# Second attention stage: the per-batch work on PE, ACT, DVE and Pool put into a deeper software-pipelined order, with the Pool waits re-counted

A Trainium2 kernel in raw Bass, reviewed for correctness before it was run.

## The reference

~~~python
import numpy as np
import jax
import jax.numpy as jnp
def _softmax(x, axis=-1):
    return jax.nn.softmax(x, axis=axis)
def _gelu(x):
    return jax.nn.gelu(x, approximate=True)
def _silu(x):
    return jax.nn.silu(x)
def _sigmoid(x):
    return jax.nn.sigmoid(x)
def _layernorm(x, axis=-1, eps=1e-05):
    m = jnp.mean(x, axis=axis, keepdims=True)
    v = jnp.var(x, axis=axis, keepdims=True)
    return (x - m) / jnp.sqrt(v + eps)
def _scatter_add(tgt, idx, src, axis=0):
    return tgt.at[idx].add(src)
def _segment_sum(src, seg, n):
    return jax.ops.segment_sum(src, seg, n)
kernel_name = 'mk_vit_tower_cls_d1_tok_img1024_r4_c0a0ec'
def setup_inputs(seed: int=0):
    np.random.seed(seed)
    _w = jnp.asarray
    def _rec_inputs():
        import jax
        import jax.numpy as jnp
        _rk = jax.random.key(seed)
        x = -0.00040386 + 0.999972 * jax.random.normal(jax.random.fold_in(_rk, 1), (128, 3, 64, 64), jnp.float32)
        cls_tok = 0.02 * jax.random.normal(jax.random.fold_in(_rk, 5), (1, 1, 256), jnp.float32)
        return (x, cls_tok)
    x, cls_tok = _rec_inputs()
    def _L0_tok_setup():
        import math
        import jax, jax.numpy as jnp
        import numpy as np
        PATCH = 16
        HIDDEN = 256
        IMG = 64
        GRID = IMG // PATCH
        N_TOK = GRID * GRID
        PDIM = 3 * PATCH * PATCH
        def make_pos_emb(n: int, d: int) -> jnp.ndarray:
            pos = jnp.arange(n, dtype=jnp.float32)[:, None]
            div = jnp.exp(jnp.arange(0, d, 2, dtype=jnp.float32) * (-math.log(10000.0) / d))
            pe = jnp.zeros((n, d), dtype=jnp.float32)
            pe = pe.at[:, 0::2].set(jnp.sin(pos * div))
            pe = pe.at[:, 1::2].set(jnp.cos(pos * div[:d // 2]))
            return pe
        key = jax.random.key(seed)
        k_img, k_w, k_b = jax.random.split(key, 3)
        img = jax.random.normal(k_img, (64, 3, IMG, IMG), dtype=jnp.float32)
        bound = 1.0 / math.sqrt(PDIM)
        W = jax.random.uniform(k_w, (HIDDEN, PDIM), minval=-bound, maxval=bound, dtype=jnp.float32)
        b = jax.random.uniform(k_b, (HIDDEN,), minval=-bound, maxval=bound, dtype=jnp.float32)
        pos_emb = make_pos_emb(N_TOK, HIDDEN)
        return {'img': img, 'W': W, 'b': b, 'pos_emb': pos_emb}
    _L0_tok_all = _L0_tok_setup()
    _L0_tok_in = {k: v for k, v in _L0_tok_all.items() if k in ('W', 'b', 'pos_emb')}
    del _L0_tok_all
    def _L0_attn_setup():
        import jax, jax.numpy as jnp
        import numpy as np
        DIM = 256
        NH = 16
        HD = DIM // NH
        DROPE = 16
        MAXSEQ = 512
        LAT = 64
        BATCH = 2
        SEQ = 512
        def _rope_freqs(max_seq, head_dim):
            inv = 1.0 / 10000.0 ** (jnp.arange(0, head_dim, 2, dtype=jnp.float32) / head_dim)
            ang = jnp.arange(max_seq, dtype=jnp.float32)[:, None] * inv[None, :]
            return (jnp.cos(ang), jnp.sin(ang))
        def _apply_decoupled_rope(x, cosf, sinf, d_rope):
            b, d1, d2, hd = x.shape
            half = d_rope // 2
            xr = x[..., :d_rope].astype(jnp.float32).reshape(b, d1, d2, half, 2)
            xa, xb = (xr[..., 0], xr[..., 1])
            c = cosf[:d1, :half][None, :, None, :]
            s = sinf[:d1, :half][None, :, None, :]
            rot = jnp.stack([xa * c - xb * s, xa * s + xb * c], axis=-1)
            rot = rot.reshape(b, d1, d2, d_rope)
            return jnp.concatenate([rot, x[..., d_rope:]], axis=-1)
        key = jax.random.key(seed)
        ks = jax.random.split(key, 8)
        def w(k, o, i):
            return jax.random.normal(k, (o, i), jnp.float32) / np.sqrt(i).astype(np.float32)
        return {'x': jax.random.normal(ks[0], (BATCH, SEQ, DIM), jnp.float32), 'wq': w(ks[1], NH * HD, DIM), 'wk_a': w(ks[2], LAT, DIM), 'wk_b': w(ks[3], NH * HD, LAT), 'wv_a': w(ks[4], LAT, DIM), 'wv_b': w(ks[5], NH * HD, LAT), 'wo': w(ks[6], DIM, NH * HD)}
    _L0_attn_all = _L0_attn_setup()
    _L0_attn_in = {k: v for k, v in _L0_attn_all.items() if k in ('wq', 'wk_a', 'wk_b', 'wv_a', 'wv_b', 'wo')}
    del _L0_attn_all
    def _L0_ffn_setup():
        import jax, jax.numpy as jnp
        import numpy as np
        N_HEAD = 16
        N_ACTIVE = 4
        D_MODEL = 256
        D_ATTN = 64
        B = 4
        S = 512
        key = jax.random.key(seed)
        ks = jax.random.split(key, 6)
        sc = 1.0 / np.sqrt(D_MODEL).astype(np.float32)
        return {'x': jax.random.normal(ks[0], (B, S, D_MODEL), jnp.float32), 'Wq': jax.random.normal(ks[1], (D_MODEL, N_HEAD * D_ATTN), jnp.float32) * sc, 'bq': jnp.zeros((N_HEAD * D_ATTN,), jnp.float32), 'Wk': jax.random.normal(ks[2], (D_MODEL, N_HEAD * D_ATTN), jnp.float32) * sc, 'bk': jnp.zeros((N_HEAD * D_ATTN,), jnp.float32), 'Wv': jax.random.normal(ks[3], (D_MODEL, N_HEAD * D_ATTN), jnp.float32) * sc, 'bv': jnp.zeros((N_HEAD * D_ATTN,), jnp.float32), 'Wr': jax.random.normal(ks[4], (D_MODEL, N_HEAD), jnp.float32) * sc, 'br': jnp.zeros((N_HEAD,), jnp.float32), 'Wo': jax.random.normal(ks[5], (N_ACTIVE * D_ATTN, D_MODEL), jnp.float32) * (1.0 / np.sqrt(N_ACTIVE * D_ATTN).astype(np.float32)), 'bo': jnp.zeros((D_MODEL,), jnp.float32)}
    _L0_ffn_all = _L0_ffn_setup()
    _L0_ffn_in = {k: v for k, v in _L0_ffn_all.items() if k in ('Wq', 'bq', 'Wk', 'bk', 'Wv', 'bv', 'Wr', 'br', 'Wo', 'bo')}
    del _L0_ffn_all
    return {'x': x, 'cls_tok': cls_tok, 'L0_tok_W': _L0_tok_in['W'], 'L0_tok_b': _L0_tok_in['b'], 'L0_tok_pos_emb': _L0_tok_in['pos_emb'], 'L0_attn_wq': _L0_attn_in['wq'], 'L0_attn_wk_a': _L0_attn_in['wk_a'], 'L0_attn_wk_b': _L0_attn_in['wk_b'], 'L0_attn_wv_a': _L0_attn_in['wv_a'], 'L0_attn_wv_b': _L0_attn_in['wv_b'], 'L0_attn_wo': _L0_attn_in['wo'], 'L0_ffn_Wq': _L0_ffn_in['Wq'], 'L0_ffn_bq': _L0_ffn_in['bq'], 'L0_ffn_Wk': _L0_ffn_in['Wk'], 'L0_ffn_bk': _L0_ffn_in['bk'], 'L0_ffn_Wv': _L0_ffn_in['Wv'], 'L0_ffn_bv': _L0_ffn_in['bv'], 'L0_ffn_Wr': _L0_ffn_in['Wr'], 'L0_ffn_br': _L0_ffn_in['br'], 'L0_ffn_Wo': _L0_ffn_in['Wo'], 'L0_ffn_bo': _L0_ffn_in['bo']}
def reference(x, cls_tok, L0_tok_W, L0_tok_b, L0_tok_pos_emb, L0_attn_wq, L0_attn_wk_a, L0_attn_wk_b, L0_attn_wv_a, L0_attn_wv_b, L0_attn_wo, L0_ffn_Wq, L0_ffn_bq, L0_ffn_Wk, L0_ffn_bk, L0_ffn_Wv, L0_ffn_bv, L0_ffn_Wr, L0_ffn_br, L0_ffn_Wo, L0_ffn_bo):
    import jax
    import jax.numpy as jnp
    def _L0_tok_ref(img, W, b, pos_emb):
        import math
        import jax, jax.numpy as jnp
        import numpy as np
        PATCH = 16
        HIDDEN = 256
        IMG = 64
        GRID = IMG // PATCH
        N_TOK = GRID * GRID
        PDIM = 3 * PATCH * PATCH
        def make_pos_emb(n: int, d: int) -> jnp.ndarray:
            pos = jnp.arange(n, dtype=jnp.float32)[:, None]
            div = jnp.exp(jnp.arange(0, d, 2, dtype=jnp.float32) * (-math.log(10000.0) / d))
            pe = jnp.zeros((n, d), dtype=jnp.float32)
            pe = pe.at[:, 0::2].set(jnp.sin(pos * div))
            pe = pe.at[:, 1::2].set(jnp.cos(pos * div[:d // 2]))
            return pe
        B, C, H, Wd = img.shape
        p = PATCH
        gh, gw = (H // p, Wd // p)
        x = img.reshape(B, C, gh, p, gw, p)
        x = jnp.transpose(x, (0, 2, 4, 1, 3, 5))
        x = x.reshape(B, gh * gw, C * p * p)
        z = jnp.einsum('bnd,hd->bnh', x, W) + b
        return z + pos_emb[None, :, :]
    def _L0_attn_ref(x, wq, wk_a, wk_b, wv_a, wv_b, wo):
        import jax, jax.numpy as jnp
        import numpy as np
        DIM = 256
        NH = 16
        HD = DIM // NH
        DROPE = 16
        MAXSEQ = 512
        LAT = 64
        BATCH = 2
        SEQ = 512
        def _rope_freqs(max_seq, head_dim):
            inv = 1.0 / 10000.0 ** (jnp.arange(0, head_dim, 2, dtype=jnp.float32) / head_dim)
            ang = jnp.arange(max_seq, dtype=jnp.float32)[:, None] * inv[None, :]
            return (jnp.cos(ang), jnp.sin(ang))
        def _apply_decoupled_rope(x, cosf, sinf, d_rope):
            b, d1, d2, hd = x.shape
            half = d_rope // 2
            xr = x[..., :d_rope].astype(jnp.float32).reshape(b, d1, d2, half, 2)
            xa, xb = (xr[..., 0], xr[..., 1])
            c = cosf[:d1, :half][None, :, None, :]
            s = sinf[:d1, :half][None, :, None, :]
            rot = jnp.stack([xa * c - xb * s, xa * s + xb * c], axis=-1)
            rot = rot.reshape(b, d1, d2, d_rope)
            return jnp.concatenate([rot, x[..., d_rope:]], axis=-1)
        b, s, _ = x.shape
        q = (x @ wq.T).reshape(b, s, NH, HD).transpose(0, 2, 1, 3)
        k = (x @ wk_a.T @ wk_b.T).reshape(b, s, NH, HD).transpose(0, 2, 1, 3)
        v = (x @ wv_a.T @ wv_b.T).reshape(b, s, NH, HD).transpose(0, 2, 1, 3)
        cosf, sinf = _rope_freqs(MAXSEQ, HD)
        q = _apply_decoupled_rope(q, cosf, sinf, DROPE)
        k = _apply_decoupled_rope(k, cosf, sinf, DROPE)
        scores = jnp.einsum('bhqd,bhkd->bhqk', q, k) / np.float32(np.sqrt(HD))
        attn = jax.nn.softmax(scores, axis=-1)
        out = jnp.einsum('bhqk,bhkd->bhqd', attn, v)
        out = out.transpose(0, 2, 1, 3).reshape(b, s, NH * HD)
        return out @ wo.T
    def _L0_ffn_ref(x, Wq, bq, Wk, bk, Wv, bv, Wr, br, Wo, bo):
        import jax, jax.numpy as jnp
        import numpy as np
        N_HEAD = 16
        N_ACTIVE = 4
        D_MODEL = 256
        D_ATTN = 64
        B = 4
        S = 512
        b, s, _ = x.shape
        dist = jax.nn.softmax(jnp.mean(x @ Wr + br, axis=1), axis=-1)
        _, idx = jax.lax.top_k(dist, N_ACTIVE)
        idx = jnp.sort(idx, axis=-1)
        def proj(W, bias):
            return (x @ W + bias).reshape(b, s, N_HEAD, D_ATTN).transpose(0, 2, 1, 3)
        Q = proj(Wq, bq)
        K = proj(Wk, bk)
        V = proj(Wv, bv)
        gather = lambda t: jnp.take_along_axis(t, idx[:, :, None, None], axis=1)
        Qs, Ks, Vs = (gather(Q), gather(K), gather(V))
        scale = 1.0 / jnp.sqrt(jnp.asarray(D_ATTN, x.dtype))
        score = jax.nn.softmax(jnp.einsum('bhqd,bhkd->bhqk', Qs, Ks) * scale, axis=-1)
        O = jnp.einsum('bhqk,bhkd->bhqd', score, Vs)
        O = O.transpose(0, 2, 1, 3).reshape(b, s, N_ACTIVE * D_ATTN)
        return O @ Wo + bo
    h = _L0_tok_ref(x, L0_tok_W, L0_tok_b, L0_tok_pos_emb)
    h = jnp.concatenate([jnp.broadcast_to(cls_tok, (h.shape[0], 1, h.shape[2])), h], axis=1)
    h = h + _L0_attn_ref(_layernorm(h, axis=-1), L0_attn_wq, L0_attn_wk_a, L0_attn_wk_b, L0_attn_wv_a, L0_attn_wv_b, L0_attn_wo)
    h = h + _L0_ffn_ref(_layernorm(h, axis=-1), L0_ffn_Wq, L0_ffn_bq, L0_ffn_Wk, L0_ffn_bk, L0_ffn_Wv, L0_ffn_bv, L0_ffn_Wr, L0_ffn_br, L0_ffn_Wo, L0_ffn_bo)
    return h
_drawn_inputs = setup_inputs
def setup_inputs(seed=0):
    import zlib
    import numpy as np
    out = dict(_drawn_inputs(seed))
    spreads = {'L0_ffn_bq': (0.0, 0.629),
     'L0_ffn_bk': (0.0, 0.8),
     'L0_ffn_bv': (0.0, 0.1),
     'L0_ffn_br': (0.0, 0.1),
     'L0_ffn_bo': (0.0, 0.1)}
    factors = {}
    for name, (base, spread) in spreads.items():
        noise = np.random.default_rng([zlib.crc32(name.encode()), seed]).standard_normal(out[name].shape)
        drawn = base * np.exp(spread * noise) if base else spread * noise
        out[name] = jnp.asarray(drawn.astype(out[name].dtype))
    for name, factor in factors.items():
        out[name] = (out[name] * factor).astype(out[name].dtype)
    return out
~~~

## The kernel before

This version passed the check below.

Parts that the change does not touch are left out, as marked.

~~~python
from contextlib import ExitStack
import concourse.bass as bass
from concourse import mybir
ALU = mybir.AluOpType
ACT = mybir.ActivationFunctionType
AX_X = mybir.AxisListType.X
F32 = mybir.dt.float32
F16 = mybir.dt.float16
I32 = mybir.dt.int32
P = 128
B = 128
D = 256
KT = D // P
NPATCH = 16
NTOK = NPATCH + 1
PDIM = 768
PKT = PDIM // P
NH1, HD1 = 16, 16
NE, HD2 = 16, 64
NSLOT = 4
EPS = 1e-5
BANK = 512
QROW = 32
IPG = P // QROW
NGRP = B // IPG
CHUNKS = [[0]] + [[4 * c + 1 + i for i in range(4)] for c in range(NPATCH // 4)]
UG = 2
UI = UG * IPG
NU = NGRP // UG
HH = NH1 // 2
ROWH = HH * NTOK
TP = IPG
NTILE = (B * NSLOT + NE * (TP - 1)) // TP
GR = 7
GU = 2 * GR
PU = GU * TP
NV = NTILE // GU
NPAIR = NTILE * TP
assert NV * GU == NTILE
TCOL = TP * NTOK
SLOTS = 3 * GR
WHEAD = 2 * KT * 192
PITCH = QROW * HD2
XS, WS = 16.0, 64.0
ROUND = 2.0 ** 23
CONSTS = {}
_at = 0
CST_FIRST = 0
for _name, _n in (("ident", P), ("own_head", HH), ("even", 1), ("odd", 1), ("eps", 1), ("eps_scaled", 1), ("cos", D), ("sin", D),
# ... lines 50 to 53 left out
    if _name == "sin":
        CST_FIRST = _at
NCONST = _at
# ... lines 57 to 60 left out
def build(nc, a, out, pair_rows):
    with ExitStack() as ctx:
        padded_rows = nc.dram_tensor("padded_rows", (NPAIR * QROW, HD2), F32, kind="Internal").ap()
        wsplit = nc.dram_tensor("wsplit", (NE, P, WHEAD), F16, kind="Internal").ap()
        def sb(name, cols, dt=F32):
            return ctx.enter_context(nc.sbuf_tensor(name, [P, cols], dt))
        def sem(name):
            return ctx.enter_context(nc.semaphore(name))
# ... lines 69 to 149 left out
        ps = ctx.enter_context(nc.psum_tensor("ps", [P, 8 * BANK], F32))
# ... lines 151 to 167 left out
        picked = sem("picked")
        bd_ready = sem("bd_ready")
        ps_clear = sem("ps_clear")
        lat_clear = sem("lat_clear")
# ... lines 172 to 240 left out
        k2_low = sem("k2_low")
        k2_twice = sem("k2_twice")
        v2_low = sem("v2_low")
        pT_high = sem("pT_high")
# ... lines 245 to 270 left out
        NPROJ = 4 * len(CHUNKS)
        HALF_PROJ = NPROJ // 2
        def pair_rows_of(v, j):
            return bass.AP(padded_rows.tensor, (v * PU + j) * PITCH, [(HD2, QROW), (IPG * PITCH, GU), (1, HD2)])
        LATE = 5 * 16
        FIRST_PART = 3
# ... lines 277 to 291 left out
        BATCHES = [list(range(n, min(n + 4, NTOK))) for n in range(0, NTOK, 4)]
        WO_BANKS = 6
        OG_FIRST = 4
        NFILL = 8
        FILL_ACT = [0, 2, 4, 6, 7]
        FILL_DVE = [1, 3, 5]
# ... lines 298 to 301 left out
        def _(sp):
# ... lines 303 to 340 left out
            def heads_of(v):
                _, head = nc.values_load_multi_w_load_instructions(
                    heads[0:1, GU * v:GU * v + GU], engines=(mybir.EngineType.SP,), min_val=0, max_val=NE - 1,
                    skip_runtime_bounds_check_because="the head of a tile, and no more than NE - 1")
                return head
            def weights_in(head, at):
# ... lines 347 to 353 left out
            def store_pairs(v, j):
                sp.dma_start(pair_rows_of(v, j), o2[QROW * j:QROW * j + QROW, v % 2])\
                    .then_inc(o2_stored[v % 2], 16)
            for v in range(NV):
                head = heads_of(v)
                weights_in(head, 2 * v)
# ... lines 360 to 363 left out
                weights_in(head, 2 * v + 1)
            for v in range(NV - 3, NV):
                sp.wait_ge(o2_ready, 2 * (v + 1))
                for j in range(IPG if v < NV - 1 else IPG // 2):
                    store_pairs(v, j)
            STORES = ((0, 4), (4, 8), (8, 12), (12, 15), (15, 17))
# ... lines 370 to 374 left out
        def _(pool):
# ... lines 376 to 399 left out
                if u >= 2:
                    pool.wait_ge(s_done, u - 1)
                pool.tensor_tensor(
                    free(kx[:, u % 2, 0, :], (ROWH, UI), (NTOK, HH), (1, NTOK)),
                    free(kr[:, 0, UI * NTOK * u:], (NTOK, UI), (0, HH), (1, NTOK)),
                    free(const("own_head"), (0, UI), (1, HH), (0, NTOK)), ALU.mult).then_inc(kx0_ready, 1)
            def normalise(u):
                pool.wait_ge(rinv_ready, u + 1)
                pool.tensor_tensor(p1[:, u % 2, :, 0:NTOK], p1[:, u % 2, :, 0:NTOK],
                                   free(rinv[:, u % 2, :], (1, 32), (0, NTOK)), ALU.mult).then_inc(norm_done, 1)
            pool.wait_ge(proj_act, HALF_PROJ)
            pool.wait_ge(proj_dve, HALF_PROJ)
            pool.wait_ge(embedded, NPATCH)
            pool.wait_ge(w_low, 4)
            expand(0)
            expand(1)
            for u in range(NU):
                if u + 2 < NU:
                    expand(u + 2)
                normalise(u)
            def low_half(n):
                pool.wait_ge(xh_ready, n + 1)
                pool.tensor_tensor(xl[:, n, :], xs[:, n % 2, :], xh[:, n, :], ALU.subtract).then_inc(xl_ready, 1)
            for n in range(NTOK):
                low_half(n)
            pool.wait_ge(pairs_ready, 1)
            def clear_gaps(u):
                pool.memset(free(xg[:, u, 0, NTOK:], (QROW, 2 * KT * PU), (1, 1)), 0.0).then_inc(xg_clear, 1)
                pool.memset(free(xg32[:, u, NTOK // 2 + 1:], (QROW // 2, 2 * KT * PU), (1, QROW // 2 - NTOK // 2 - 1)),
                            0.0).then_inc(xg_clear, 1)
            gaps = (QROW, 2 * GU * IPG), (1, QROW - NTOK)
            clear_gaps(0)
            pool.memset(free(q2[:, 0, 0, NTOK:], *gaps), 0.0).then_inc(gap_clear, 1)
            pool.memset(k2l32, 0.0).then_inc(gap_clear, 1)
            pool.memset(free(p2[:, 0, 0, NTOK:], (QROW, 2 * GU), (1, QROW - NTOK)), 0.0).then_inc(gap_clear, 1)
            for u in range(2):
                pool.memset(free(bd[:, u, 0, 0, NTOK:], *gaps), 0.0).then_inc(bd_clear, 1)
            clear_gaps(1)
            pool.wait_ge(ld["late"], LATE)
            def add_bias(n):
                pool.tensor_tensor(h[:, n, :], h[:, n, :], bo[:, :], ALU.add).then_inc(hbo_ready, 1)
            def biased(v):
                return min(NTOK, max(0, 2 * (v - 1)))
            def keys_twice(v, r):
                pool.wait_ge(k2_ready, 2 * v + r + 1)
                if v >= 2:
                    pool.wait_ge(s2_done, 2 * (v - 1))
                if r == 0 and v == 0:
                    pool.wait_ge(xg_clear, 4)
                    pool.wait_ge(bd_clear, 2)
                elif r == 1 and v >= 1:
                    pool.wait_ge(bd_ready, 4 * v)
                elif r == 0 and biased(v):
                    pool.wait_ge(hbo_ready, biased(v))
                else:
                    pool.wait_ge(k2_twice, 2 * v + r)
                lo, n = GR * TCOL * r, GR * TCOL
                pool.tensor_copy(k2[0:HD2, v % 2, lo:lo + n], k2[HD2:P, v % 2, lo:lo + n]).then_inc(k2_twice, 1)
            def split_weights(v):
                pool.wait_ge(p2T_ready, v + 1)
                used = lambda x: free(p2Tx[:, v % 2, x], (QROW, GU), (1, NTOK))
                full = free(p2T[:, v % 2], (QROW, GU), (1, NTOK))
                if v >= 2:
                    pool.wait_ge(bd_ready, 4 * (v - 1))
                pool.wait_ge(k2_twice, min(2 * v + 3, 2 * NV))
                pool.tensor_copy(used(0), full).then_inc(pT_high, 1)
                pool.wait_ge(pT_high, v + 1)
                pool.tensor_tensor(used(1), full, used(0), ALU.subtract).then_inc(pT_low, 1)
            def block_diagonal(v, r, x):
                if x:
                    pool.wait_ge(pT_low, v + 1)
                elif v >= 2:
                    pool.wait_ge(pv2_done, 2 * (v - 2) + r + 1)
                pool.tensor_tensor(free(bd[:, v % 2, x, GR * r, :], (P, GR), (QROW, IPG), (1, NTOK)),
                                   free(p2Tx[:, v % 2, x, GR * r], (QROW, GR), (0, IPG), (1, NTOK)),
                                   free(quad[:, :], (0, GR), (1, IPG), (0, NTOK)), ALU.mult).then_inc(bd_ready, 1)
            pool.wait_ge(made, 2)
            for v in range(NV + 1):
                if v < NV:
                    keys_twice(v, 0)
                if v >= 1:
                    split_weights(v - 1)
                    for r in range(2):
                        for x in range(2):
                            block_diagonal(v - 1, r, x)
                if v < NV:
                    keys_twice(v, 1)
                    if v >= 1:
                        pool.wait_ge(k2_twice, 2 * v + 2)
                    for n in range(biased(v), biased(v + 1)):
                        add_bias(n)
            for i in range(2):
                pool.wait_ge(o2_stored[i], len(range(i, NV, 2)) * IPG * 16)
            pool.wait_ge(idx_ready, 1)
            for s in range(NSLOT):
                pool.indirect_dma_start(og[:, s, :], None, padded_rows,
                                        bass.IndirectOffsetOnAxis(ap=idx[:, s:s + 1], axis=0))\
                    .then_inc(og_ready[s], 16)
        @block.scalar
        def _(act):
            def turned(c, k):
                i = (turned_pairs(c - 1) if c else 0) + k
                act.wait_ge(xn_turned, i + 1)
                if c >= 2:
                    act.wait_ge(proj_in, 4 * (c - 2) + 2)
                    act.wait_ge(lat_in, c - 1)
                n = min(2, len(CHUNKS[c]) - 2 * k) * P
                nc.scalar.activation(free(xnT[:, c % 2, 0, 2 * P * k:], (512, KT), (1, n)),
                                     free(bank(2 + k), (256, KT), (1, n)), ACT.Copy).then_inc(xnT_ready, 1)
            def project_out(r):
                act.wait_ge(proj_in, r + 1)
                chunk = CHUNKS[r // 4]
                nc.scalar.activation(free((qr if r % 4 < 2 else kr)[:, r % 2, chunk[0]:], (1, len(chunk)), (NTOK, B)),
                                     free(bank(4 + r % 4), (P, len(chunk)), (1, P)), ACT.Copy).then_inc(proj_act, 1)
            act.wait_ge(ld["cst"], 16)
            act.wait_ge(lat_clear, 1)
            def deviation(n):
                act.wait_ge(mv_ready, n + 1)
                nc.scalar.activation(sd[:, n:n + 1], mv[:, n, 1:2], ACT.Sqrt, bias=const("eps")).then_inc(sd_ready, 1)
            def latents_out(c):
                chunk = CHUNKS[c]
                act.wait_ge(lat_in, c + 1)
                for g in range(UG):
                    nc.scalar.activation(
                        free(lat[:, chunk[0] + P * g:], (1, len(chunk)), (QROW * UI, NU), (QROW, IPG)),
                        free(bank(2, g), (P, len(chunk)), (UI, NU), (UG, IPG)), ACT.Copy).then_inc(lat_ready, 1)
            def split_high(s):
                act.wait_ge(ld[f"w{s}"], 16)
                nc.scalar.activation(wring[:, NE // 2 * (s % 2):NE // 2 * (s % 2 + 1), s // 2, 0, :],
                                     wst[:, s, :].rearrange("p (e d) -> p e d", e=NE // 2), ACT.Copy, scale=WS)\
                    .then_inc(w_high, 1)
            deviation(0)
            for c in range(1, len(CHUNKS) + 1):
                positions = CHUNKS[c] if c < len(CHUNKS) else []
                for n in positions[:3]:
                    deviation(n)
                    if n == positions[0] and c >= 2:
                        project_out(4 * (c - 2) + 2)
                for k in range(-(-len(CHUNKS[c - 1]) // 2)):
# ... lines 539 to 618 left out
            def fill_out(v, f):
                at = NFILL * v + f
                act.wait_ge(fill_done, at + 1)
                if v >= 2 and f == 0:
                    act.wait_ge(v2_in, 2 * (v - 1))
                    act.wait_ge(qk_done, 2 * (v - 1))
                first, n = fill_tokens(f)
                nc.scalar.activation(free(xg[:, v % 2, f // 2, first:], (QROW, PU), (1, n)),
                                     free(bank(fill_bank(at)), (1, PU), (PU, n)), ACT.Copy).then_inc(fill_act, 1)
            def q_out(v, r):
                act.wait_ge(qk_done, 2 * v + r + 1)
                if v < 2:
                    act.wait_ge(gap_clear, 1)
                else:
                    act.wait_ge(s2_done, 2 * (v - 1))
                    act.wait_ge(q2_low, 2 * (v - 1))
                nc.scalar.activation(free(q2[0:HD2, v % 2, GR * r, :], (P, GR), (QROW, IPG), (1, NTOK)),
                                     free(bank(2 + r)[0:HD2], (TCOL, GR), (NTOK, IPG), (1, NTOK)), ACT.Copy,
                                     scale=1 / (XS * WS)).then_inc(q2_ready, 1)
            def k_high(v, r):
                act.wait_ge(qk_done, 2 * v + r + 1)
                if v >= 2:
                    act.wait_ge(s2_done, 2 * (v - 1))
                    act.wait_ge(k2_twice, 2 * (v - 1))
                lo, n = GR * TCOL * r, GR * TCOL
                nc.scalar.activation(k2[HD2:P, v % 2, lo:lo + n], bank(2 + r, 0, n)[HD2:P], ACT.Copy,
                                     scale=1 / (XS * WS)).then_inc(k2_ready, 1)
            def v_out(v, r):
                act.wait_ge(v2_in, 2 * v + r + 1)
                if v >= 2:
                    act.wait_ge(pv2_done, 2 * (v - 1))
                    act.wait_ge(v2_low, 2 * (v - 1))
                nc.scalar.activation(free(v2[:, v % 2, 0, GR * r, :], (1, GR * HD2)), bank(4, 0, GR * HD2), ACT.Copy,
                                     scale=1 / (XS * WS)).then_inc(v2_ready, 1)
            def pick(v):
                act.wait_ge(s2_done, 2 * (v + 1))
                if v >= 2:
                    act.wait_ge(p2T_ready, v - 1)
                    act.wait_ge(rs2_ready, v - 1)
                for j in range(IPG):
                    rows = slice(QROW * j, QROW * j + QROW)
                    nc.scalar.activation(free(p2[rows, v % 2, 0, :], (GR * QROW, 2), (QROW, GR), (1, NTOK)),
                                         free(bank(5, NTOK * j)[rows], (BANK, 2), (TCOL, GR), (1, NTOK)),
                                         ACT.Copy).then_inc(picked, 1)
            def exponent(v):
                act.wait_ge(sub2_done, v + 1)
                nc.scalar.activation(p2[:, v % 2, :, 0:NTOK], p2[:, v % 2, :, 0:NTOK], ACT.Exp,
                                     scale=HD2 ** -0.5).then_inc(exp2_done, 1)
            for f in FILL_ACT:
                fill_out(0, f)
            for v in range(NV):
                def next_fill(f):
                    if v + 1 < NV:
                        fill_out(v + 1, f)
                if v >= 1:
                    pick(v - 1)
                q_out(v, 0)
                k_high(v, 0)
                next_fill(0)
                if v >= 1:
                    exponent(v - 1)
                v_out(v, 0)
                next_fill(2)
                q_out(v, 1)
                k_high(v, 1)
                next_fill(4)
                v_out(v, 1)
                next_fill(6)
                next_fill(7)
            pick(NV - 1)
            exponent(NV - 1)
            act.wait_ge(ld["late"], LATE)
            nc.scalar.activation(free(wo2x[:, 0, 0, :], (1, KT * D)), free(wo2[:, 0, :], (1, KT * D)), ACT.Copy,
                                 scale=WS).then_inc(wo2_high, 1)
            act.wait_ge(o2_ready, 2 * NV)
            for j in range(IPG // 2, IPG):
                act.dma_start(pair_rows_of(NV - 1, j), o2[QROW * j:QROW * j + QROW, (NV - 1) % 2])\
                    .then_inc(o2_stored[(NV - 1) % 2], 16)
            for k in range(KT):
                s = 2 * k + 1
                act.wait_ge(og_ready[s], 16)
                for lo, hi in ((0, OG_FIRST), (OG_FIRST, NTOK)):
                    nc.scalar.activation(free(og2[:, lo, HD2 * s:], (D, hi - lo), (1, HD2)),
                                         free(og[:, s, HD2 * lo:], (HD2, hi - lo), (1, HD2)), ACT.Copy)\
                        .then_inc(og2_act, 1)
                for i, batch in enumerate(BATCHES):
                    e = len(BATCHES) * k + i
                    act.wait_ge(og_turned, e + 1)
                    if k == 1 and i >= 2:
                        act.wait_ge(wo2_done, BATCHES[i - 2][-1] + 1)
                    n = P * len(batch)
                    nc.scalar.activation(turned_heads(k, i, 0), bank(turn_bank(k, i), 0, n), ACT.Copy, scale=XS)\
                        .then_inc(ogT_high, 1)
        @block.vector
        def _(dve):
            dve.memset(ps[:, 0:4 * BANK], 0.0).then_inc(ps_clear, 1)
            def norm_stats(n):
                if n:
                    dve.wait_ge(embedded, n)
                    dve.wait_ge(hb_ready, n)
                    dve.tensor_tensor(h[:, n, :], bank((n - 1) % 2, 0, D), h[:, n, :], ALU.add).then_inc(h_ready, 1)
                    dve.wait_ge(h_ready, n)
                dve.bn_stats(stats[:, n, :], h[:, n, :]).then_inc(st_ready, 1)
                dve.wait_ge(st_ready, n + 1)
                dve.bn_aggr(mv[:, n, :], stats[:, n, :]).then_inc(mv_ready, 1)
            def norm_out(n):
                dve.wait_ge(sd_ready, n + 1)
                dve.reciprocal(rstd[:, n:n + 1], sd[:, n:n + 1]).then_inc(rstd_ready, 1)
                dve.wait_ge(rstd_ready, n + 1)
                if n >= 8:
                    c = (n - 8 + 3) // 4
# ... lines 730 to 754 left out
            for c in range(1, len(CHUNKS) + 1):
                if c < len(CHUNKS):
                    for n in CHUNKS[c]:
                        norm_stats(n)
                        if n != CHUNKS[c][0]:
                            norm_out(n - 1)
                        elif c >= 2:
                            project_out(4 * (c - 2) + 3)
                    norm_out(CHUNKS[c][-1])
# ... lines 764 to 784 left out
            def scores(u):
                return free(bank(2 * (u % 2)), (BANK, 2), (NTOK, 16), (1, NTOK))
            def soft_in(u):
                dve.wait_ge(s_done, u + 1)
                dve.tensor_reduce(mx[:, u % 2, :], scores(u), AX_X, ALU.max).then_inc(mx_ready, 1)
# ... lines 790 to 796 left out
            for i in range(NU + 3):
# ... lines 798 to 804 left out
                if i < NU:
                    soft_in(i)
                if i == 0:
                    v_out(9)
# ... lines 809 to 942 left out
            def fill_out(v, f):
                at = NFILL * v + f
                dve.wait_ge(fill_done, at + 1)
                if v >= 2 and f == 1:
                    dve.wait_ge(v2_in, 2 * (v - 1))
                    dve.wait_ge(qk_done, 2 * (v - 1))
# ... lines 949 to 951 left out
            def low_halves(v, r):
# ... lines 953 to 960 left out
                    out=free(q2[HD2:P, v % 2, GR * r, :], *rows),
                    in0=free(bank(2 + r)[0:HD2], (TCOL, GR), (NTOK, IPG), (1, NTOK)), scalar=1 / (XS * WS),
                    in1=free(q2[0:HD2, v % 2, GR * r, :], *rows), op0=ALU.mult, op1=ALU.subtract).then_inc(q2_low, 1)
                dve.wait_ge(k2_ready, 2 * v + r + 1)
                dve.scalar_tensor_tensor(
                    out=k2l[0:HD2, v % 2, lo:lo + n], in0=bank(2 + r, 0, n)[HD2:P], scalar=1 / (XS * WS),
                    in1=k2[HD2:P, v % 2, lo:lo + n], op0=ALU.mult, op1=ALU.subtract).then_inc(k2_low, 1)
            def v_low(v, r):
                dve.wait_ge(v2_ready, 2 * v + r + 1)
                if v >= 2:
                    dve.wait_ge(pv2_done, 2 * (v - 1))
                dve.scalar_tensor_tensor(
                    out=free(v2[:, v % 2, 1, GR * r, :], (1, GR * HD2)), in0=bank(4, 0, GR * HD2),
                    scalar=1 / (XS * WS), in1=free(v2[:, v % 2, 0, GR * r, :], (1, GR * HD2)),
                    op0=ALU.mult, op1=ALU.subtract).then_inc(v2_low, 1)
            def soft_in(v):
                dve.wait_ge(picked, IPG * (v + 1))
                dve.tensor_reduce(mx[:, v % 2, 0:GU], p2[:, v % 2, :, 0:NTOK], AX_X, ALU.max).then_inc(mx2_ready, 1)
                dve.wait_ge(mx2_ready, v + 1)
                dve.tensor_tensor(p2[:, v % 2, :, 0:NTOK], p2[:, v % 2, :, 0:NTOK],
                                  free(mx[:, v % 2, :], (1, GU), (0, NTOK)), ALU.subtract).then_inc(sub2_done, 1)
            def soft_out(v):
                dve.wait_ge(exp2_done, v + 1)
                if v < 2:
                    dve.wait_ge(gap_clear, 3)
                if v >= 2:
                    dve.wait_ge(pT_low, v - 1)
                dve.transpose(free(p2T[:, v % 2], (1, GU * QROW)), free(p2[:, v % 2], (1, GU * QROW)))\
                    .then_inc(p2T_ready, 1)
                dve.tensor_reduce(rs[:, v % 2, 0:GU], p2[:, v % 2, :, 0:NTOK], AX_X, ALU.add).then_inc(rs2_ready, 1)
                dve.wait_ge(rs2_ready, v + 1)
                if v >= 2:
                    dve.wait_ge(o2_ready, 2 * (v - 1))
                dve.reciprocal(rinv[:, v % 2, 0:GU], rs[:, v % 2, 0:GU]).then_inc(rinv2_ready, 1)
            def head_out(v, r):
                dve.wait_ge(pv2_done, 2 * v + r + 1)
                dve.wait_ge(rinv2_ready, v + 1)
                if v >= 2:
                    dve.wait_ge(o2_stored[v % 2], v // 2 * IPG * 16)
                dve.tensor_tensor(o2[:, v % 2, GR * r:GR * r + GR, :], free(bank(7), (HD2, GR), (1, HD2)),
                                  free(rinv[:, v % 2, GR * r:], (1, GR), (0, HD2)), ALU.mult).then_inc(o2_ready, 1)
            for f in FILL_DVE:
                fill_out(0, f)
            for v in range(NV):
                def next_fill(f):
                    if v + 1 < NV:
                        fill_out(v + 1, f)
                if v >= 1:
                    soft_in(v - 1)
                low_halves(v, 0)
                next_fill(1)
                if v == 0:
                    one_hot(2 * PU, NPAIR)
                if v >= 1:
                    soft_out(v - 1)
                v_low(v, 0)
                next_fill(3)
                low_halves(v, 1)
                next_fill(5)
                v_low(v, 1)
                if v >= 1:
                    head_out(v - 1, 0)
                    head_out(v - 1, 1)
            soft_in(NV - 1)
            soft_out(NV - 1)
            head_out(NV - 1, 0)
            head_out(NV - 1, 1)
            dve.wait_ge(wo2_high, 1)
            dve.scalar_tensor_tensor(out=free(wo2x[:, 1, 0, :], (1, KT * D)), in0=free(wo2[:, 0, :], (1, KT * D)),
                                     scalar=WS, in1=free(wo2x[:, 0, 0, :], (1, KT * D)), op0=ALU.mult,
                                     op1=ALU.subtract).then_inc(wo2_split, 1)
            def lay_out(s):
                dve.wait_ge(og_ready[s], 16)
                for lo, hi in ((0, OG_FIRST), (OG_FIRST, NTOK)):
                    dve.tensor_copy(free(og2[:, lo, HD2 * s:], (D, hi - lo), (1, HD2)),
                                    free(og[:, s, HD2 * lo:], (HD2, hi - lo), (1, HD2))).then_inc(og2_dve, 1)
            def low_heads(k, i):
                e = len(BATCHES) * k + i
                dve.wait_ge(ogT_high, e + 1)
                dve.scalar_tensor_tensor(out=turned_heads(k, i, 1), in0=bank(turn_bank(k, i), 0, P * len(BATCHES[i])),
                                         scalar=XS, in1=turned_heads(k, i, 0), op0=ALU.mult, op1=ALU.subtract)\
                    .then_inc(ogT_ready, 1)
            lay_out(0)
            low_heads(0, 0)
            low_heads(0, 1)
            lay_out(2)
            for i in range(2, len(BATCHES)):
                low_heads(0, i)
            low_heads(1, 0)
            for i, batch in enumerate(BATCHES):
                if i + 1 < len(BATCHES):
                    low_heads(1, i + 1)
                for n in batch:
                    dve.wait_ge(wo2_done, n + 1)
                    dve.wait_ge(hbo_ready, n + 1)
                    dve.scalar_tensor_tensor(out=h[:, n, :], in0=bank(2 + n % WO_BANKS, 0, D), scalar=1 / (XS * WS),
                                             in1=h[:, n, :], op0=ALU.mult, op1=ALU.add).then_inc(y_ready, 1)
        @block.tensor
        def _(pe):
            def embed(n):
                c, i = divmod(n - 1, 4)
                pe.wait_ge(ld[f"x{c}" if c else f"x0_{i}"], 16)
                if n > 2:
                    pe.wait_ge(h_ready, n - 2)
                for k in range(PKT):
                    mm = pe.matmul(bank((n - 1) % 2, 0, D), xT[:, c, k, i * P:(i + 1) * P], tokw[:, k, :],
                                   start=k == 0, stop=k == PKT - 1)
                mm.then_inc(embedded, 1)
            def turn(c, k):
                pe.wait_ge(xn_ready, CHUNKS[c][min(2 * k + 1, len(CHUNKS[c]) - 1)] + 1)
                if c >= 1 and k == 0:
                    pe.wait_ge(lat_ready, UG * c)
                if c >= 2 and k == 1:
                    pe.wait_ge(xnT_ready, turned_pairs(c - 1))
                for i, n in enumerate(CHUNKS[c][2 * k:2 * k + 2]):
# ... lines 1076 to 1112 left out
            for c in range(1, len(CHUNKS) + 1):
                positions = CHUNKS[c] if c < len(CHUNKS) else []
                for n in positions[:3]:
                    embed(n)
                    if n == positions[0] and c >= 2:
                        keys(c - 2)
                if c == 1:
# ... lines 1120 to 1184 left out
            def sum_tokens(n):
                pe.wait_ge(xl_ready, n + 1)
                for k in range(KT):
                    for x in (xh, xl):
                        mm = pe.matmul(bank(4 + k, 0, P), x[:, n, P * k:P * k + P], ident16[:, :],
                                       start=n == 0 and x is xh, stop=n == NTOK - 1 and x is xl)
                return mm
            SUM_LAG = 5
# ... lines 1193 to 1217 left out
            def gather(v, f):
                at = NFILL * v + f
                if v == 2 and f == 0:
                    pe.wait_ge(pairs_ready, 2)
                before = [i for i in range(at) if fill_bank(i) == fill_bank(at)]
# ... lines 1223 to 1239 left out
            TERMS = [(k, w, x) for k in range(KT) for w, x in ((0, 0), (1, 0), (0, 1))]
# ... lines 1241 to 1256 left out
            def v_of(v, r):
# ... lines 1258 to 1265 left out
                    dst = bank(4, HD2 * i, HD2 * i + HD2)
                    pe.matmul(dst, free(tile_head[:, t:t + 1], (0, P)), wb[:, P:], start=True, stop=False)
                    for m, (k, w, x) in enumerate(TERMS):
                        mm = pe.matmul(dst, xg[:, v % 2, KT * x + k, P * g:P * g + P],
                                       wring[:, slot_of(t), k, w, P:], start=False, stop=m == len(TERMS) - 1)
                mm.then_inc(v2_in, 1)
            def scores2(v, r):
                pe.wait_ge(q2_low, 2 * v + r + 1)
                pe.wait_ge(k2_low, 2 * v + r + 1)
                pe.wait_ge(k2_twice, 2 * v + r + 1)
                if v == 0:
                    pe.wait_ge(gap_clear, 2)
                if v >= 1:
                    pe.wait_ge(picked, IPG * v)
                for i in range(GR):
                    g = GR * r + i
                    dst = bank(5 + r, TCOL * i, TCOL * i + TCOL)
                    pe.matmul(dst, q2[:, v % 2, g, :], k2[:, v % 2, TCOL * g:TCOL * g + TCOL], start=True, stop=False)
                    mm = pe.matmul(dst, q2[:, v % 2, g, :], k2l[:, v % 2, TCOL * g:TCOL * g + TCOL],
                                   start=False, stop=True)
                mm.then_inc(s2_done, 1)
            def weigh2(v, r):
                pe.wait_ge(bd_ready, 4 * v + 2 * r + 2)
                if v < 2:
                    pe.wait_ge(bd_clear, 2)
                pe.wait_ge(v2_low, 2 * v + r + 1)
                if 2 * v + r >= 1:
                    pe.wait_ge(o2_ready, 2 * v + r)
                for i in range(GR):
                    g = GR * r + i
                    for m, (b, x) in enumerate(((0, 0), (0, 1), (1, 0))):
                        mm = pe.matmul(bank(7, HD2 * i, HD2 * i + HD2), bd[:, v % 2, b, g, :], v2[:, v % 2, x, g, :],
                                       start=m == 0, stop=m == 2)
                mm.then_inc(pv2_done, 1)
            keep_awake(0)
            pe.wait_ge(b_split, 1)
            pe.wait_ge(pairs_ready, 1)
            for f in range(NFILL):
                gather(0, f)
            for v in range(NV):
                def next_fills(*fs):
                    for f in fs:
                        if v + 1 < NV:
                            gather(v + 1, f)
                gathered(v)
                qk(v, 0)
                next_fills(0, 1)
                v_of(v, 0)
                next_fills(2, 3)
                qk(v, 1)
                next_fills(4)
                scores2(v, 0)
                next_fills(5)
                v_of(v, 1)
                next_fills(6, 7)
                if v >= 1:
                    weigh2(v - 1, 0)
                scores2(v, 1)
                if v >= 1:
                    weigh2(v - 1, 1)
            weigh2(NV - 1, 0)
            weigh2(NV - 1, 1)
            pe.wait_ge(ld["late"], LATE)
            def turn_heads(k, i):
                e = len(BATCHES) * k + i
                pe.wait_ge(og2_dve, 2 * (k + 1) - (i == 0))
                pe.wait_ge(og2_act, 2 * (k + 1) - (i == 0))
                if k == 1:
                    pe.wait_ge(ogT_ready, i + 1 if i < 2 else e - 1)
                for at, n in enumerate(BATCHES[i]):
                    mm = pe.transpose(bank(turn_bank(k, i), P * at, P * at + P), og2[:, n, P * k:P * k + P], ident)
                mm.then_inc(og_turned, 1)
            for i in range(2):
                pe.wait_ge(o2_stored[i], len(range(i, NV, 2)) * IPG * 16)
            keep_awake(24)
            pe.wait_ge(wo2_split, 1)
            for i in range(len(BATCHES)):
                turn_heads(0, i)
            turn_heads(1, 0)
            for i, batch in enumerate(BATCHES):
                if i + 1 < len(BATCHES):
                    turn_heads(1, i + 1)
                pe.wait_ge(ogT_ready, len(BATCHES) + i + 1)
                for at, n in enumerate(batch):
                    if n >= WO_BANKS:
                        pe.wait_ge(y_ready, n - WO_BANKS + 1)
                    terms = [(k, x, w) for k in range(KT) for x, w in ((0, 0), (0, 1), (1, 0))]
                    for m, (k, x, w) in enumerate(terms):
                        mm = pe.matmul(bank(2 + n % WO_BANKS, 0, D), turned_heads(k, i, x)[:, P * at:P * at + P],
                                       wo2x[:, w, k, :], start=m == 0, stop=m == len(terms) - 1)
                    mm.then_inc(wo2_done, 1)
def constants(np, br):
    part = np.arange(P)
    tab = np.zeros((P, NCONST), np.float32)
    def put(name, value):
        lo, hi = CONSTS[name]
        tab[:, lo:hi] = value
    put("ident", np.eye(P))
    put("before", part[:, None] < part[None, :])
    put("one", 1.0)
    put("tri", (np.arange(NE)[None, :] < np.arange(NE)[:, None]).reshape(1, -1))
    put("tile_starts", np.arange(B // TP)[None, :] * TP)
    put("pair", np.arange(NPAIR)[None, :])
    put("row", part[:, None])
    put("own_head", part[:, None] // HD1 == np.arange(HH)[None, :])
    put("even", (part[:, None] // HD1) % 2 == 0)
    put("odd", (part[:, None] // HD1) % 2 == 1)
# ... lines 1373 to 1382 left out
def kernel(**inputs):
# ... lines 1384 to 1420 left out
    aps = {n: nc.dram_tensor(f"in_{n}", v.shape, mb.dt.from_np(v.dtype), kind="ExternalInput").ap()
           for n, v in arrays.items()}
    out = nc.dram_tensor("out", (B, NTOK, D), F32, kind="ExternalOutput").ap()
    pair_rows = nc.dram_tensor("pair_rows", (NPAIR, NTOK * HD2), F32, kind="Internal").ap()
# ... lines 1425 to 1428 left out
~~~

## The change

The routed-head attention runs as NV = 10 batches of two halves, and the change reorders each engine's work so that no engine stands idle on a fresh result. The second score half of a batch moves into the next trip, and its second weighted sum moves one trip on, to two trips after its batch's own. Picking, softmax, head output and the block-diagonal copies are moved to match. The Pool waits around `keys_twice` and `split_weights` are re-counted for the new order, while buffers, banks and arithmetic stay as they were.

~~~diff
--- before.py
+++ after.py
@@ -443,15 +443,17 @@
             def keys_twice(v, r):
                 pool.wait_ge(k2_ready, 2 * v + r + 1)
                 if v >= 2:
                     pool.wait_ge(s2_done, 2 * (v - 1))
-                if r == 0 and v == 0:
+                if v == 0 and r == 0:
                     pool.wait_ge(xg_clear, 4)
                     pool.wait_ge(bd_clear, 2)
-                elif r == 1 and v >= 1:
-                    pool.wait_ge(bd_ready, 4 * v)
                 elif r == 0 and biased(v):
                     pool.wait_ge(hbo_ready, biased(v))
+                elif r == 0 and v >= 2:
+                    pool.wait_ge(bd_ready, 4 * (v - 2) + 2)
+                elif r == 1 and v >= 2:
+                    pool.wait_ge(bd_ready, 4 * (v - 1))
                 else:
                     pool.wait_ge(k2_twice, 2 * v + r)
                 lo, n = GR * TCOL * r, GR * TCOL
                 pool.tensor_copy(k2[0:HD2, v % 2, lo:lo + n], k2[HD2:P, v % 2, lo:lo + n]).then_inc(k2_twice, 1)
@@ -460,9 +462,9 @@
                 used = lambda x: free(p2Tx[:, v % 2, x], (QROW, GU), (1, NTOK))
                 full = free(p2T[:, v % 2], (QROW, GU), (1, NTOK))
                 if v >= 2:
                     pool.wait_ge(bd_ready, 4 * (v - 1))
-                pool.wait_ge(k2_twice, min(2 * v + 3, 2 * NV))
+                pool.wait_ge(k2_twice, min(2 * v + 4, 2 * NV))
                 pool.tensor_copy(used(0), full).then_inc(pT_high, 1)
                 pool.wait_ge(pT_high, v + 1)
                 pool.tensor_tensor(used(1), full, used(0), ALU.subtract).then_inc(pT_low, 1)
             def block_diagonal(v, r, x):
@@ -473,22 +475,25 @@
                 pool.tensor_tensor(free(bd[:, v % 2, x, GR * r, :], (P, GR), (QROW, IPG), (1, NTOK)),
                                    free(p2Tx[:, v % 2, x, GR * r], (QROW, GR), (0, IPG), (1, NTOK)),
                                    free(quad[:, :], (0, GR), (1, IPG), (0, NTOK)), ALU.mult).then_inc(bd_ready, 1)
             pool.wait_ge(made, 2)
-            for v in range(NV + 1):
-                if v < NV:
-                    keys_twice(v, 0)
+            def block_diagonals(v, r):
+                for x in range(2):
+                    block_diagonal(v, r, x)
+            for v in range(NV):
+                keys_twice(v, 0)
+                if v >= 2:
+                    block_diagonals(v - 2, 1)
+                keys_twice(v, 1)
                 if v >= 1:
                     split_weights(v - 1)
-                    for r in range(2):
-                        for x in range(2):
-                            block_diagonal(v - 1, r, x)
-                if v < NV:
-                    keys_twice(v, 1)
-                    if v >= 1:
-                        pool.wait_ge(k2_twice, 2 * v + 2)
-                    for n in range(biased(v), biased(v + 1)):
-                        add_bias(n)
+                    block_diagonals(v - 1, 0)
+                for n in range(biased(v), biased(v + 1)):
+                    add_bias(n)
+            block_diagonals(NV - 2, 1)
+            split_weights(NV - 1)
+            block_diagonals(NV - 1, 0)
+            block_diagonals(NV - 1, 1)
             for i in range(2):
                 pool.wait_ge(o2_stored[i], len(range(i, NV, 2)) * IPG * 16)
             pool.wait_ge(idx_ready, 1)
             for s in range(NSLOT):
@@ -669,17 +674,17 @@
             for v in range(NV):
                 def next_fill(f):
                     if v + 1 < NV:
                         fill_out(v + 1, f)
-                if v >= 1:
-                    pick(v - 1)
                 q_out(v, 0)
                 k_high(v, 0)
                 next_fill(0)
                 if v >= 1:
-                    exponent(v - 1)
+                    pick(v - 1)
                 v_out(v, 0)
                 next_fill(2)
+                if v >= 1:
+                    exponent(v - 1)
                 q_out(v, 1)
                 k_high(v, 1)
                 next_fill(4)
                 v_out(v, 1)
@@ -1004,25 +1009,27 @@
             for v in range(NV):
                 def next_fill(f):
                     if v + 1 < NV:
                         fill_out(v + 1, f)
-                if v >= 1:
-                    soft_in(v - 1)
                 low_halves(v, 0)
                 next_fill(1)
                 if v == 0:
                     one_hot(2 * PU, NPAIR)
+                if v >= 2:
+                    head_out(v - 2, 1)
+                v_low(v, 0)
                 if v >= 1:
-                    soft_out(v - 1)
-                v_low(v, 0)
+                    soft_in(v - 1)
                 next_fill(3)
                 low_halves(v, 1)
                 next_fill(5)
+                if v >= 1:
+                    soft_out(v - 1)
                 v_low(v, 1)
                 if v >= 1:
                     head_out(v - 1, 0)
-                    head_out(v - 1, 1)
             soft_in(NV - 1)
+            head_out(NV - 2, 1)
             soft_out(NV - 1)
             head_out(NV - 1, 0)
             head_out(NV - 1, 1)
             dve.wait_ge(wo2_high, 1)
@@ -1309,8 +1316,12 @@
                             gather(v + 1, f)
                 gathered(v)
                 qk(v, 0)
                 next_fills(0, 1)
+                if v >= 1:
+                    scores2(v - 1, 1)
+                if v >= 2:
+                    weigh2(v - 2, 1)
                 v_of(v, 0)
                 next_fills(2, 3)
                 qk(v, 1)
                 next_fills(4)
@@ -1319,11 +1330,10 @@
                 v_of(v, 1)
                 next_fills(6, 7)
                 if v >= 1:
                     weigh2(v - 1, 0)
-                scores2(v, 1)
-                if v >= 1:
-                    weigh2(v - 1, 1)
+            scores2(NV - 1, 1)
+            weigh2(NV - 2, 1)
             weigh2(NV - 1, 0)
             weigh2(NV - 1, 1)
             pe.wait_ge(ld["late"], LATE)
             def turn_heads(k, i):
~~~

## The check

The check is the build for the chip, then a run in the instruction-level simulator with its race detector on. The run must end, and the outputs must be finite and agree with the reference within bounds. The ways it can end:

A. it passes
B. a data race: two accesses to the same memory (SBUF, PSUM or DRAM) that nothing orders, a PSUM bank conflict among them
C. a semaphore race: a wait that different increments can meet, or an increment or clear that is not ordered with a wait and can change what the wait sees
D. deadlock or hang: instructions wait on each other for ever, whether the build finds the cycle, the simulator stops, or the run times out
E. NaN or inf turns up in an output or on the way
F. wrong values: finite, but they differ from the reference by more than the check allows
G. a read of memory that was never written or still holds another tile's data, or an access out of bounds
H. the build refuses the kernel: no space, an operand or instruction that the hardware rules do not allow, or a check of the builder such as low-precision accumulation
I. the chip stops the program with an error

## The review, before the run

NTILE = 140 and GU = 14, so NV = 10.

**Counts.** Every shared semaphore still rises in (v, r) order.
- `s2_done`: trip v issues `scores2(v-1, 1)`, then `scores2(v, 0)`. The tail adds (9, 1), giving 20.
- `pv2_done`: trip v issues `weigh2(v-2, 1)`, then `weigh2(v-1, 0)`. The tail adds (8,1), (9,0), (9,1).
- `o2_ready`: `head_out` follows the same sequence.
- `bd_ready`: trip v adds (v-2, 1), then (v-1, 0). After half r of batch v it is 4v+2r+2, which is what `weigh2` awaits.
- `hbo_ready`: trips 1 to 9 add biases 0 to 16, 17 in all.

**Deadlock, trip v.**
- PE `weigh2(v-2, 1)` needs Pool past `keys_twice(v, 0)`. That needs ACT `k_high(v, 0)`, which in this trip needs only `qk(v, 0)`, already issued.
- ACT `pick(v-1)` needs `scores2(v-1, 1)`, issued before `v_of(v, 0)`.
- ACT `v_out(v, 0)` needs `pv2_done >= 2(v-1)`, which is `weigh2(v-2, 1)`, also earlier on PE.
- DVE `soft_in(v-1)` follows `v_low(v, 0)`. ACT `exponent(v-1)` comes after both of its producers.
- With fills alternating over two banks, gathers 4 to 7 wait on fills 2 to 5. Each of those needs only earlier PE work.
- `weigh2(v-1, 0)` needs `split_weights(v-1)`, hence `soft_out(v-1)` and `keys_twice(v, 1)`; neither waits on it.
- SP seems to store batch v-3 in trip v, since its tail covers the last three. That needs `head_out(v-3, 1)`, now in DVE trip v-1. No cycle.
- In the tail, `head_out(NV-2, 1)` precedes `soft_out(NV-1)`, and Pool issues `block_diagonals(NV-2, 1)` before it needs the last `p2T`.

**Reuse.**
- Banks 5 and 6: `scores2(v, 0)` waits `picked >= 4v`. `scores2(v, 1)` comes later under the same count. Safe.
- Bank 7: `weigh2` waits `o2_ready >= 2v+r`. Safe.
- Banks 2 and 3: `scores2(v-1, 1)` still precedes `qk(v, 1)` on PE, so bank 3 keeps even a transitive ordering.
- `q2`, `k2`: writers wait `s2_done >= 2(v-1)`, which names `scores2(v-2, 1)`. Safe.
- `v2`: `v_out` and `v_low` wait `pv2_done >= 2(v-1)`. Safe.
- `p2Tx[v%2]` now lives a trip longer. `split_weights(v)` waits `bd_ready >= 4(v-1)`, the last read of batch v-2. Two buffers suffice.
- `bd`: the x = 0 copy waits `pv2_done >= 2(v-2)+r+1`. Safe.
- `rinv`: `soft_out` waits `o2_ready >= 2(v-1)`, met by `head_out(v-2, 1)` one trip earlier.
- `o2`: guarded by `o2_stored`. `p2`: guarded by `p2T_ready` and `rs2_ready`.

**Least trust: Pool around `keys_twice`.** It copies partitions 64–127 onto 0–63. The old code waited for its predecessor and made its successor wait as well.
- Before-waits are still exact: `hbo_ready` for r = 0, v ≥ 2, and `bd_ready >= 4(v-1)` for r = 1. The new branch `elif r == 0 and v >= 2` is unreachable because `biased(v)` is nonzero there. This is harmless.
- After `keys_twice(v, 1)`, `split_weights(v-1)` waits for 2v+2. Correct.
- After `keys_twice(v, 0)` with v ≥ 2, `block_diagonal(v-2, 1, 0)` starts with no wait on `k2_twice`.

The Trainium skill's GPSIMD page says consecutive Pool instructions are no barrier between cores, but the hazard needs shared bytes. `block_diagonal` reads `p2Tx` and `quad` and writes `bd`; `keys_twice` touches only `k2`. `scores2`, which reads the copied half of `k2`, waits on `k2_twice` itself. The full-width copies then run on all cores, and `keys_twice(v, 1)` waits for them, so the two `k2_twice` increments stay in order. Only a checker that treats a partition-shifted Pool copy as unordered with its successor would object.

**Numerics, shapes, uninitialised reads.** No operand changes, and the `gap_clear` and `bd_clear` waits remain.

A 0.62, B 0.18, C 0.07, D 0.08, E 0.01, F 0.02, G 0.01, H 0.005, I 0.005.

Forecast: A.

## The result

The version failed with a data race.

~~~text
RaceCondition: Serialization hazard (Pool instruction with Q7 core 0 reading SBUF partitions 64-79 then Pool instruction with Q7 core 4 reading SBUF partitions 64-79): the earlier instruction is Pool instruction #101 and engine Pool is only synchronized with Pool instructions through #100 when the current instruction issues; two Q7 cores both reading, or both writing, the same 16 SBUF partitions at the same time can corrupt data and hang the Pool engine (seen on trn2 hardware). Make the Pool engine wait for the earlier instruction's completion before it issues the current one.
Earlier instruction:
I-1333 :  PL TensorCopy wait:S[hbo_ready]>=2 out=[dt.float16@r3_set+17920:[[25600, 64], [1, 476]]] in=[dt.float16@r3_set+1656320:[[25600, 64], [1, 476]]]  update:S[k2_twice]++1
Current instruction:
I-1334 :  PL TensorTensor out=[dt.float16@r1_set+9600:[[25088, 128], [32, 28], [1, 17]]] in=[dt.float16@r3_set+21952:[[25600, 128], [32, 7], [0, 4], [1, 17]], dt.float32@quad_set:[[4, 128], [0, 7], [1, 4], [0, 17]]] op=AluOpType.mult  update:S[bd_ready]++1
~~~

## The repair

A later version passed the same check. Against the failing version:

~~~diff
--- before.py
+++ after.py
@@ -471,18 +471,20 @@
                 if x:
                     pool.wait_ge(pT_low, v + 1)
                 elif v >= 2:
                     pool.wait_ge(pv2_done, 2 * (v - 2) + r + 1)
                 pool.tensor_tensor(free(bd[:, v % 2, x, GR * r, :], (P, GR), (QROW, IPG), (1, NTOK)),
                                    free(p2Tx[:, v % 2, x, GR * r], (QROW, GR), (0, IPG), (1, NTOK)),
                                    free(quad[:, :], (0, GR), (1, IPG), (0, NTOK)), ALU.mult).then_inc(bd_ready, 1)
             pool.wait_ge(made, 2)
             def block_diagonals(v, r):
+                if r == 1:
+                    pool.wait_ge(k2_twice, min(2 * v + 5, 2 * NV))
                 for x in range(2):
                     block_diagonal(v, r, x)
             for v in range(NV):
                 keys_twice(v, 0)
                 if v >= 2:
                     block_diagonals(v - 2, 1)
                 keys_twice(v, 1)
                 if v >= 1:
                     split_weights(v - 1)
~~~

## Why

**The fault.** `keys_twice` is a Pool copy across partitions: `pool.tensor_copy(k2[0:HD2, ...], k2[HD2:P, ...])`. With HD2 = 64 it reads partitions 64–127 and writes 0–63. In the tool text the input offset is 1656320 = 64 × 25600 + 17920, which is partition 64 at the output's own offset. The message puts core 0 at partitions 64–79, a block that core 4 serves in a full-width instruction. A full-width Pool instruction that reads SBUF and overlaps the copy can therefore have core 4 reading the same sixteen partitions as core 0. The detector forbids that overlap even where the bytes differ.

**The trip.** The copy carries `wait:S[hbo_ready]>=2`. `biased(v)` is 2 only at v = 2, so this is `keys_twice(2, 0)`. The next Pool compute instruction is the first one in `block_diagonals(0, 1)`, which is `block_diagonal(0, 1, 0)`. Its x is 0 and its v is below 2, so neither branch adds a wait. The printed TensorTensor indeed shows none, and it reads `p2Tx` and `quad` on all 128 partitions. In code order the instruction before the copy is `add_bias(1)`, whose increment meets `hbo_ready` 2. That agrees with Pool being synchronised through #100 while the copy is #101.

**How the wait was lost.** The old order followed `keys_twice(v, 0)` with `split_weights(v - 1)`. Its wait, `min(2 * v + 3, 2 * NV)` with the argument v - 1, came to 2v + 1, exactly that copy's increment. The change placed `block_diagonals(v - 2, 1)` after the first copy and moved `split_weights` behind the second, raising its wait to `2 * v + 4`. The second copy is covered. Nothing took over for the first.

Trips 0 and 1 escape, because there `keys_twice(v, 1)` comes next and waits `k2_twice` 2v + 1 through the `else` branch. Trips 2 to 9 all have the exposed order. From trip 4 the block-diagonal has a `pv2_done` wait, but it names `weigh2(v - 4, 1)`, which does not depend on this copy. Only trip 2 was reported; the later trips are counted from the code.

**The repair.** `block_diagonals` gains, for r == 1, `pool.wait_ge(k2_twice, min(2 * v + 5, 2 * NV))`. In trip t its argument is t - 2, so the threshold is 2t + 1, the increment of `keys_twice(t, 0)`. In the two tail calls it caps at 20, which `split_weights(8)` has already awaited. The r == 0 call needs nothing, since `split_weights` stands before it. Pool waits on copies it has already issued, so no new cycle arises.

This is a cure. Pool now holds the full-width instruction until the shifted copy has completed, which is what the message asks for, and the version with it passed. These two lines are the whole repair.

**Unrelated lines.** The new orders on ACT, DVE and PE play no part in this message. Neither does the unreachable branch `elif r == 0 and v >= 2`. The repair leaves all of them as they were.

**Not settled.** The run stopped at the first hazard. It does not show whether the overlap would have produced wrong values.

## On a chip

The tool message says that two Q7 cores reading the same 16 SBUF partitions at once can corrupt data and hang the Pool engine, and that this was seen on trn2 hardware, so harm on a chip is possible. The Trainium skill's GPSIMD page supports the overlap, since one core may start the next Pool instruction while others still work on the last, but the harm it names is stale reads of another core's writes. The read-against-read harm rests on the message alone, and no chip run is shown.

## The review in hindsight

The review found the exact place: "After `keys_twice(v, 0)` with v ≥ 2, `block_diagonal(v-2, 1, 0)` starts with no wait on `k2_twice`." It then closed it with "the hazard needs shared bytes", gave B 0.18 and chose A. That rule was taken from the stale-read case on the GPSIMD page and assumed to be the only hazard between Pool instructions.

The code that passed spoke against it. It waited for `k2_twice` 2v + 2 directly before `add_bias`, which touches only `h` and `bo`. It made the first `keys_twice` wait for `xg_clear` and `bd_clear`, and later ones for `hbo_ready`, none of which concerns `k2`. As far as the printed code shows, those waits protect no shared bytes; they fence the shifted copy off from its Pool neighbours on both sides. The review even saw that the old code "made its successor wait as well", yet did not require the same of the new successor.

It also wrote that "Only a checker that treats a partition-shifted Pool copy as unordered with its successor would object". The check did run a race detector, so that sentence described the failure rather than ruling it out. The counts of the other semaphores were not contradicted by the run.

## What to carry to other kernels

A Pool instruction whose input or output starts off partition 0 can make one Q7 core read or write partitions that another core serves in a full-width instruction, so the next Pool instruction can clash with it even when they share no bytes. A wait on a semaphore that has no data in common with its instruction is often a fence; before moving it or raising its count, ask which neighbour it was covering.
